# A change to a kernel

A Trainium2 kernel in Tile. Each change is traced through the code before it is run; then its result is given, and at the end why.

## The inputs

From the reference program:

~~~python
kernel_name = 'mk_prb_d1_jaxref_r4_e43d69'
_drawn_inputs = setup_inputs
def setup_inputs(seed: int=0):
    np.random.seed(seed)
    _w = jnp.asarray
    def _L0_attn_setup():
        import jax, jax.numpy as jnp
        import numpy as np
        import math
        D_MODEL = 256
        NUM_HEADS = 16
        D_HEAD = D_MODEL // NUM_HEADS
        N_FREQ = D_HEAD // 2 + 1
        COMPRESSION_RATIO = 0.5
        def _spectral_filter(t, mask):
            tf = jnp.fft.rfft(t, axis=-1)
            tf = tf * mask
            return jnp.fft.irfft(tf, n=t.shape[-1], axis=-1).astype(t.dtype)
        key = jax.random.key(seed)
        k_x, k_qkv, k_out, k_b, k_m = jax.random.split(key, 5)
        B, S = (2, 512)
        x = jax.random.normal(k_x, (B, S, D_MODEL), dtype=jnp.float32)
        w_qkv = jax.random.normal(k_qkv, (D_MODEL, 3 * D_MODEL), dtype=jnp.float32) / math.sqrt(D_MODEL)
        w_out = jax.random.normal(k_out, (D_MODEL, D_MODEL), dtype=jnp.float32) / math.sqrt(D_MODEL)
        b_out = jax.random.normal(k_b, (D_MODEL,), dtype=jnp.float32) * 0.01
        init_logit = math.log(COMPRESSION_RATIO / (1.0 - COMPRESSION_RATIO))
        mask_logits = init_logit + 0.1 * jax.random.normal(k_m, (N_FREQ,), dtype=jnp.float32)
        return {'x': x, 'w_qkv': w_qkv, 'w_out': w_out, 'b_out': b_out, 'mask_logits': mask_logits}
    _L0_attn_in = _L0_attn_setup()
    def _L0_ffn_setup():
        import jax, jax.numpy as jnp
        import numpy as np
        import math
        BETA = 0.9
        THRESHOLD = 1.0
        NUM_STEPS = 5
        ALPHA = 2.0
        @jax.custom_vjp
        def spike_fn(u):
            return (u > 0).astype(u.dtype)
        def _spike_fwd(u):
            return (spike_fn(u), u)
        def _spike_bwd(u, g):
            s = jnp.pi / 2.0 * ALPHA * u
            return (g * (ALPHA / 2.0) / (1.0 + s * s),)
        spike_fn.defvjp(_spike_fwd, _spike_bwd)
        key = jax.random.key(seed)
        k1, k2, k3 = jax.random.split(key, 3)
        n_embd = 256
        x = jax.random.normal(k1, (4, 512, n_embd), dtype=jnp.float32)
        W_fc = jax.random.normal(k2, (4 * n_embd, n_embd), dtype=jnp.float32) / math.sqrt(n_embd)
        W_proj = jax.random.normal(k3, (n_embd, 4 * n_embd), dtype=jnp.float32) / math.sqrt(4 * n_embd)
        return {'x': x, 'W_fc': W_fc, 'W_proj': W_proj}
    _L0_ffn_in = _L0_ffn_setup()
    _d = {'L0_attn_x': _L0_attn_in['x'], 'L0_attn_w_qkv': _L0_attn_in['w_qkv'], 'L0_attn_w_out': _L0_attn_in['w_out'], 'L0_attn_b_out': _L0_attn_in['b_out'], 'L0_attn_mask_logits': _L0_attn_in['mask_logits'], 'L0_ffn_W_fc': _L0_ffn_in['W_fc'], 'L0_ffn_W_proj': _L0_ffn_in['W_proj']}
    _x0 = _d['L0_attn_x']
    _d['L0_attn_x'] = jax.random.normal(jax.random.fold_in(jax.random.key(seed), 1), (2, 2048, 256), dtype=_x0.dtype)
    del _x0
    return _d
def setup_inputs(seed=0):
    import zlib
    import numpy as np
    out = dict(_drawn_inputs(seed))
    spreads = {}
    factors = {'L0_attn_b_out': 7.009, 'L0_attn_mask_logits': 35.705}
    for name, (base, spread) in spreads.items():
        noise = np.random.default_rng([zlib.crc32(name.encode()), seed]).standard_normal(out[name].shape)
        drawn = base * np.exp(spread * noise) if base else spread * noise
        out[name] = jnp.asarray(drawn.astype(out[name].dtype))
    for name, factor in factors.items():
        out[name] = (out[name] * factor).astype(out[name].dtype)
    return out
~~~

## The kernel

This version passes the check below.

~~~python
from contextlib import ExitStack
import concourse.bass as bass
import concourse.tile as tile
from concourse import mybir
from concourse.bass import ds
from concourse.masks import make_identity
from concourse._compat import with_exitstack
F32 = mybir.dt.float32
F32R = mybir.dt.float32r
BF16 = mybir.dt.bfloat16
I32 = mybir.dt.int32
AF = mybir.ActivationFunctionType
ALU = mybir.AluOpType
AX = mybir.AxisListType
PSUM = bass.MemoryType.PSUM
DRAM = bass.MemoryType.DRAM
P = 128
B, S, D = 2, 2048, 256
H, DH = 16, 16
FF = 4 * D
NBLK = B * S // 512
NFP = FF // 256
VW = H * 17 + 15
EPS = 1e-5
HALF_UP = 65 / 128
MLIMIT_BITS = 0x42000000
@with_exitstack
def tile_spectral_attention_spiking_ffn(
    ctx: ExitStack,
    tc: tile.TileContext,
    x: bass.AP,
    wqk_t: bass.AP,
    wv: bass.AP,
    w_out: bass.AP,
    b_out: bass.AP,
    logits: bass.AP,
    wfc_t: bass.AP,
    wpr_t: bass.AP,
    dft: bass.AP,
    pick: bass.AP,
    blk: bass.AP,
    out: bass.AP,
):
    nc = tc.nc
    V, A, G, T, SP = nc.vector, nc.scalar, nc.gpsimd, nc.tensor, nc.sync
    ORDERED = {T.engine, A.engine, V.engine, G.engine, SP.engine}
    def f(t):
        return t.bitcast(F32)
    const = ctx.enter_context(tc.tile_pool(name="const", bufs=1))
    dram = ctx.enter_context(tc.tile_pool(name="dram", bufs=1, space=DRAM))
    ps2 = ctx.enter_context(tc.tile_pool(name="ps2", bufs=3, space=PSUM))
    ps1 = ctx.enter_context(tc.tile_pool(name="ps1", bufs=1, space=PSUM))
    def psum2():
        return ps2.tile([P, 2, 512], F32, tag="ps2", name="ps2")
    def psum1(tag):
        return ps1.tile([P, 512], F32, tag=tag, name=tag)
    qkd = [dram.tile([2, 4 * P, S], F32, tag=f"qkd{b}", name=f"qkd{b}") for b in range(B)]
    mhl = [dram.tile([H, 2, S], F32, tag=f"mhl{b}", name=f"mhl{b}") for b in range(B)]
    xtd = dram.tile([D, S], F32, tag="xtd", name="xtd")
    resd = dram.tile([B * S, D], F32, tag="resd", name="resd")
    atd = [[dram.tile([H, DH + 1, 1024], F32, tag=f"atd{b}{h}", name=f"atd{b}{h}") for h in range(2)]
           for b in range(B)]
    ident = const.tile([P, P], F32, tag="ident", name="ident")
    make_identity(nc, ident)
    vaug = [const.tile([P, S // P, VW], F32, tag=f"vaug{b}", name=f"vaug{b}") for b in range(B)]
    bias_o = const.tile([P, D], F32, tag="bias_o", name="bias_o")
    wo_h = const.tile([P, 2, D], F32R, tag="wo_h", name="wo_h")
    wo_l = const.tile([P, 2, D], F32R, tag="wo_l", name="wo_l")
    wfc_h = const.tile([P, 2, FF], F32R, tag="wfc_h", name="wfc_h")
    wfc_l = const.tile([P, 2, FF], F32R, tag="wfc_l", name="wfc_l")
    wpr_h = const.tile([P, 8, D], F32R, tag="wpr_h", name="wpr_h")
    wpr_l = const.tile([P, 8, D], F32R, tag="wpr_l", name="wpr_l")
    wl_h = const.tile([32, D], F32R, tag="wl_h", name="wl_h")
    wl_l = const.tile([32, D], F32R, tag="wl_l", name="wl_l")
    wqk_h = const.tile([P, 2, 512], F32R, tag="wqk_h", name="wqk_h")
    wqk_l = const.tile([P, 2, 512], F32R, tag="wqk_l", name="wqk_l")
    wv_h = const.tile([P, 2, D], F32R, tag="wv_h", name="wv_h")
    wv_l = const.tile([P, 2, D], F32R, tag="wv_l", name="wv_l")
    bk = const.tile([P, 64], BF16, tag="bk", name="bk")
    nm = [const.tile([64, 8], F32, tag=f"nm{b}", name=f"nm{b}") for b in range(B)]
    off = [const.tile([64, 4], F32, tag=f"off{b}", name=f"off{b}") for b in range(B)]
    qst = [const.tile([P, 1024], F32R, tag=f"qst{i}", name=f"qst{i}") for i in range(2)]
    kst = [const.tile([P, S], F32R, tag=f"kst{i}", name=f"kst{i}") for i in range(2)]
    wide = ctx.enter_context(tc.tile_pool(name="wide", bufs=6))
    def wide_tile(name):
        return wide.tile([P, 1024], F32, tag="wide", name=name)
    wa = tc.alloc_tile_pool(name="wa", bufs=1)
    wk = tc.alloc_tile_pool(name="wk", bufs=2)
    def load_x(n):
        t = wide_tile("x").rearrange("p (t d) -> p t d", d=D)
        SP.dma_start(t[:], x[n * 512:(n + 1) * 512, :].rearrange("(t p) d -> p t d", p=P))
        return t
    ordered = tc.manual_schedule(engines=ORDERED)
    ordered.__enter__()
    NA = NBLK // 2
    xs = {0: wide_tile("x").rearrange("p (t d) -> p t d", d=D)}
    for t in range(2):
        SP.dma_start(xs[0][:, 2 * t:2 * t + 2, :],
                     x[t * 256:(t + 1) * 256, :].rearrange("(t p) d -> p t d", p=P))
    lg = wa.tile([9, 1], F32, tag="lg", name="lg")
    A.dma_start(lg[:], logits[:])
    pk = wa.tile([9, P], F32, tag="pk", name="pk")
    A.dma_start(pk[:], pick[:])
    gd = wa.tile([P, P], F32, tag="gd", name="gd")
    A.dma_start(gd[:], dft[:])
    wraw = wa.tile([P, 4, D], F32, tag="wraw", name="wraw")
    SP.dma_start(wraw[:], wqk_t.rearrange("(m p) d -> p m d", p=P))
    wvr = wa.tile([P, 2, D], F32, tag="wvr", name="wvr")
    SP.dma_start(wvr[:], wv.rearrange("(c p) n -> p c n", p=P))
    xs[1] = load_x(1)
    bkf = wa.tile([P, 64], F32, tag="bkf", name="bkf")
    A.dma_start(bkf[:], blk[:])
    for n in range(2, NA):
        xs[n] = load_x(n)
    NB = S // 256
    xs[NB] = const.tile([P, 2, D], F32, tag="xnb", name="xnb")
    SP.dma_start(xs[NB][:], x[NB * 256:(NB + 1) * 256, :].rearrange("(t p) d -> p t d", p=P))
    MAGIC = 0x5F3759DF
    def moments(pool, tiles):
        nt = len(tiles)
        st = pool.tile([P, 10, 6], F32, tag="st", name="st")
        mv = pool.tile([P, 10, 2], F32, tag="mv", name="mv")
        sm = pool.tile([P, 4, 10], F32, tag="sm", name="sm")
        steps = []
        for t, xt in enumerate(tiles):
            steps.append(lambda t=t, xt=xt: (V.bn_stats(st[:, t, :], xt),
                                             V.bn_aggr(mv[:, t, :], st[:, t, :])))
        var, rt, t1, nmean = (sm[:, i, 0:nt] for i in range(4))
        def guess():
            V.tensor_scalar(var, mv[:, 0:nt, 1], EPS, None, ALU.add)
            V.tensor_scalar(nmean, mv[:, 0:nt, 0], -1.0, None, ALU.mult)
            V.tensor_scalar(rt.bitcast(I32), var.bitcast(I32), -0.5, float(MAGIC), ALU.mult, ALU.add)
        def refine():
            for _ in range(3):
                V.scalar_tensor_tensor(t1, rt, -0.5, rt, ALU.mult, ALU.mult)
                V.tensor_tensor(t1, t1, var, ALU.mult)
                V.scalar_tensor_tensor(rt, t1, 1.5, rt, ALU.add, ALU.mult)
        def apply(eng=G):
            for t, xt in enumerate(tiles):
                eng.tensor_scalar(xt, xt, nmean[:, t:t + 1], rt[:, t:t + 1], ALU.add, ALU.mult)
        return steps, [guess, refine], apply
    def rows(t):
        return [t[:, i, :] for i in range(t.shape[1])]
    def run(steps):
        for step in steps:
            step()
    xn = xs
    stats, solve0, apply0 = moments(wk, rows(xn[0]))
    run(stats)
    A.activation(lg[:], lg[:], AF.Exp, scale=-1.0)
    V.tensor_scalar(lg[:], lg[:], 1.0, None, ALU.add)
    V.reciprocal(lg[:], lg[:])
    pm = psum1("acc")
    T.matmul(pm[:, 0:1], pk[:], lg[:], start=True, stop=True)
    mg = wa.tile([P, P], F32, tag="mg", name="mg")
    mk = wa.tile([P, 1], F32, tag="mk", name="mk")
    V.tensor_copy(mk[:], pm[:, 0:1])
    V.tensor_scalar(mg[:], gd[:], mk[:], None, ALU.mult)
    pm = psum1("misc")
    T.matmul(pm[:, :P], gd[:], mg[:], start=True, stop=True)
    cf = wa.tile([P, P], F32, tag="cf", name="cf")
    A.copy(cf[:], pm[:, :P])
    run(solve0)
    apply0(V)
    stats, solve1, apply1 = moments(wk, rows(xn[1]))
    run(stats)
    def transpose_x(n, xt):
        pt = psum2()
        for c in range(2):
            for t in range(4):
                T.transpose(pt[:, c, t * P:(t + 1) * P], xt[:, t, c * P:(c + 1) * P], ident[:])
        xh = wk.tile([P, 2, 512], F32R, tag="xh", name="xh")
        xl = wk.tile([P, 2, 512], F32R, tag="xl", name="xl")
        A.copy(xh[:], pt[:])
        V.tensor_tensor(xl[:], pt[:], f(xh[:]), ALU.subtract)
        return xh, xl
    def join(n, xh, xl):
        if n < NA - 2:
            xf = wk.tile([P, 1024], F32, tag="xf", name="xf", bufs=1)
        else:
            xf = wide_tile("xf")
        v = xf.rearrange("p (c t) -> p c t", c=2)
        G.tensor_tensor(v, f(xh[:]), f(xl[:]), ALU.add)
        return v
    def store_x(n, v, eng):
        eng.dma_start(xtd[:, n * 512:(n + 1) * 512].rearrange("(c p) t -> p c t", p=P), v)
    tops = {}
    def qk(n, o, xh, xl, sq, between=None):
        b, blkn = n // 4, n % 4
        pq = psum2()
        for i in range(2):
            m = 2 * o + i
            k = 0
            for c in range(2):
                for w, r in ((wqk_h, xh), (wqk_l, xh), (wqk_h, xl)):
                    T.matmul(pq[:, i, :], w[:, c, m * P:(m + 1) * P], r[:, c, :],
                             start=(k == 0), stop=(k == 5))
                    k += 1
        if between is not None:
            between()
        hi = wk.tile([P, 2, 512], F32R, tag="qh", name="qh")
        lo = wk.tile([P, 2, 512], F32R, tag="ql", name="ql")
        A.activation(sq[:, 2 * o:2 * o + 2, :], pq[:], AF.Square)
        A.copy(hi[:], pq[:])
        V.tensor_tensor(lo[:], pq[:], f(hi[:]), ALU.subtract)
        for part, src in enumerate((hi, lo)):
            SP.dma_start(
                qkd[b][part, o * 256:(o + 1) * 256, blkn * 512:(blkn + 1) * 512].rearrange(
                    "(m p) t -> p m t", p=P), f(src[:]))
    def square_sums(b, n, os, pn, sq):
        for o in os:
            for m in range(2):
                T.matmul(pn[o * 32:(o + 1) * 32, :], bk[:, m * 32:(m + 1) * 32], sq[:, 2 * o + m, :],
                         start=(m == 0), stop=(m == 1))
        rows = slice(os[0] * 32, (os[-1] + 1) * 32)
        V.tensor_reduce(nm[b][rows, n:n + 1], pn[rows, :], AX.X, ALU.max)
    def norms(n, sq):
        pn = psum1("acc")
        square_sums(0, n, (0,) if n == NA - 1 else (0, 1), pn, sq)
        hl = wk.tile([H, 512], F32R, tag="hl", name="hl")
        A.copy(hl[:], pn[0:H, :])
        SP.dma_start(mhl[0][:, 0, n * 512:(n + 1) * 512], f(hl[:]))
    def largest(b, o, n):
        rows = slice(o * 32, (o + 1) * 32)
        V.tensor_reduce(off[b][rows, 0:1], nm[b][rows, 0:n], AX.X, ALU.max)
        pt = psum1("misc")
        T.transpose(pt[0:1, 0:32], off[b][rows, 0:1], ident[rows, rows])
        V.tensor_reduce(off[b][0:1, 1 + o:2 + o], pt[0:1, 0:32], AX.X, ALU.max)
    def key_row(b):
        gt = wide_tile("gt")[0:1, :]
        V.tensor_copy(gt.bitcast(F32R), off[b][0:1, 2:3].to_broadcast([1, 1024]))
        return gt
    def both(b):
        V.tensor_tensor(off[b][0:1, 3:4], off[b][0:1, 1:2], off[b][0:1, 2:3], ALU.add)
    def store_top(b, gt, eng=SP):
        for hf in range(2):
            eng.dma_start(mhl[b][:, 1, hf * 1024:(hf + 1) * 1024].unsqueeze(0),
                          gt.unsqueeze(1).to_broadcast([1, H, 1024]))
    def vproj(n, xh, xl):
        b, blkn = n // 4, n % 4
        pv = psum2()
        for t in range(4):
            k = 0
            for c in range(2):
                for w, r in ((wv_h, xh), (wv_l, xh), (wv_h, xl)):
                    T.matmul(pv[:, t // 2, (t % 2) * D:(t % 2 + 1) * D],
                             r[:, c, t * P:(t + 1) * P], w[:, c, :],
                             start=(k == 0 and t % 2 == 0), stop=(k == 5 and t % 2 == 1),
                             skip_group_check=True)
                    k += 1
            if t == 1:
                yield
        va = vaug[b][:, blkn * 4:(blkn + 1) * 4, :H * 17].rearrange(
            "p t (h d) -> p t h d", d=17)[:, :, :, :DH]
        A.copy(va, pv.rearrange("p a (t h d) -> p (a t) h d", t=2, d=DH))
    groups = [(b, hf, pr) for b in range(B) for hf in range(2) for pr in range(H // 2)]
    def load_offsets(gi, eng=SP):
        b, hf, pr = groups[gi]
        for i in range(2):
            eng.dma_start(f(qst[gi % 2][i * 64 + 48:i * 64 + 50, :]),
                          mhl[b][2 * pr + i, :, hf * 1024:(hf + 1) * 1024])
    def stack_queries(dst, src, eng):
        for part, o, n in ((0, 0, 2), (1, 2 * DH, 1)):
            v = src(part).unsqueeze(0)
            eng.dma_start(f(dst[o:o + n * DH, :]), v.to_broadcast([n] + list(v.shape[1:])) if n > 1 else src(part))
    def stack_keys(dst, src, eng):
        eng.dma_start(f(dst[0:2 * DH, :]), src(slice(0, 2)))
        eng.dma_start(f(dst[2 * DH:3 * DH, :]), src(0))
    def load_queries(gi, eng):
        b, hf, pr = groups[gi]
        for i in range(2):
            r = (2 * pr + i) * DH
            stack_queries(qst[gi % 2][i * 64:(i + 1) * 64, :],
                          lambda part: qkd[b][part, r:r + DH, hf * 1024:(hf + 1) * 1024], eng)
    def load_keys(gi, eng, cols=slice(0, S)):
        b, hf, pr = groups[gi]
        for i in range(2):
            r = 256 + (2 * pr + i) * DH
            stack_keys(kst[gi % 2][i * 64:(i + 1) * 64, cols],
                       lambda part: qkd[b][part, r:r + DH, cols], eng)
    for b in range(B):
        G.memset(vaug[b][:, :, H * 17:], 1.0)
        G.memset(vaug[b][:, :, :H * 17].rearrange("p t (h d) -> p t h d", d=17)[:, :, :, DH], 1.0)
    for i in range(2):
        G.memset(f(qst[i][:]), 0.0)
        G.memset(f(kst[i][:]), -1.0)
    pw = psum2()
    for c in range(2):
        for m in range(4):
            T.matmul(pw[:, c, m * P:(m + 1) * P], wraw[:, m, c * P:(c + 1) * P], cf[:],
                     start=(m == 0), stop=(m == 3), skip_group_check=True)
    A.copy(wqk_h[:], pw[:])
    V.tensor_tensor(wqk_l[:], pw[:], f(wqk_h[:]), ALU.subtract)
    xt = transpose_x(0, xn.pop(0))
    A.copy(wv_h[:], wvr[:])
    G.tensor_tensor(wv_l[:], wvr[:], f(wv_h[:]), ALU.subtract)
    V.tensor_copy(bk[:], bkf[:])
    run(solve1)
    apply1()
    sqs, xhl, xfs = {}, {}, {}
    late = []
    def all_keys():
        square_sums(0, NA - 1, (1,), psum1("acc"), sqs[NA - 1])
        late.append(vproj(NA - 2, *xhl[NA - 2]))
        next(late[0])
        largest(0, 1, NA)
        late.append(key_row(0))
        for i in range(2):
            SP.dma_start(f(qst[0][i * 64 + 49:i * 64 + 50, :]), late[1])
    for n in range(NA):
        xhl[n] = xt
        xh, xl = xt
        sqs[n] = wk.tile([P, 4, 512], BF16, tag="sq", name="sq")
        qk(n, 1, xh, xl, sqs[n])
        if n > 0:
            norms(n - 1, sqs.pop(n - 1))
        if n + 1 < NA:
            xt = transpose_x(n + 1, xn.pop(n + 1))
        if n < 2:
            stats, solve, apply = moments(wk, rows(xn[n + 2]))
            run(stats)
        qk(n, 0, xh, xl, sqs[n], all_keys if n == NA - 1 else None)
        if n < 2:
            run(solve)
            apply()
        if n == 1:
            load_queries(0, SP)
            load_keys(0, SP, slice(0, 1024))
        if n == 2:
            for i in range(2):
                SP.dma_start(f(qst[0][i * 64 + 48:i * 64 + 49, :]), mhl[0][i:i + 1, 0, 0:1024])
        if n < NA - 2:
            list(vproj(n, xh, xl))
        xfs[n] = join(n, xh, xl)
        if n < NA - 2:
            store_x(n, xfs.pop(n), G)
    next(late[0], None)
    norms(NA - 1, sqs.pop(NA - 1))
    last = vproj(NA - 1, *xhl[NA - 1])
    next(last)
    largest(0, 0, NA)
    both(0)
    store_top(0, late[1])
    next(last, None)
    ordered.__exit__(None, None, None)
    top = nc.values_load(off[0][0:1, 3:4].bitcast(I32))
    wk.release()
    wa.release()
    def exact_maxima(b):
        first = b * len(groups) // B
        q, k = qst[(first + 1) % 2], kst[(first + 1) % 2]
        with tc.tile_pool(name="gp", bufs=1) as gp:
            mx = gp.tile([P, S // P, 2], F32, tag="mx", name="mx")
            mm = gp.tile([P, S // P], F32, tag="mm", name="mm")
            mmh = gp.tile([P, S // P], F32R, tag="mmh", name="mmh")
            mml = gp.tile([P, S // P], F32R, tag="mml", name="mml")
            V.memset(f(q[32:64, :]), 0.0)
            with tc.For_i(0, H, 1) as h:
                stack_keys(k, lambda part: qkd[b][part, ds(h * DH + 256, DH), :], G)
                for hf in range(2):
                    stack_queries(q, lambda part: qkd[b][part, ds(h * DH, DH), hf * 1024:(hf + 1) * 1024], G)
                    for t in range(8):
                        for c in range(2):
                            pp = psum2()
                            for i in range(2):
                                kc = (2 * c + i) * 512
                                T.matmul(pp[:, i, :], q[0:64, t * P:(t + 1) * P], k[0:64, kc:kc + 512],
                                         start=True, stop=True)
                            V.tensor_reduce(mx[:, hf * 8 + t, c:c + 1], pp[:], AX.XY, ALU.max)
                V.tensor_reduce(mm[:], mx[:], AX.X, ALU.max)
                V.tensor_copy(mmh[:], mm[:])
                V.tensor_tensor(mml[:], mm[:], f(mmh[:]), ALU.subtract)
                for c, src in enumerate((mmh, mml)):
                    with nc.allow_non_contiguous_dma(reason="row maxima"):
                        G.dma_start(mhl[b][ds(h, 1), c, :].rearrange("o (t p) -> p (o t)", p=P),
                                     f(src[:]))
        load_offsets(first, G)
    with tc.If(top > MLIMIT_BITS):
        exact_maxima(0)
    wb = ctx.enter_context(tc.tile_pool(name="wb", bufs=2))
    ordered = tc.manual_schedule(engines=ORDERED)
    ordered.__enter__()
    prob, acc = {}, {}
    dve = []
    def scores(k, j):
        gi, c = divmod(k, S // P)
        sc = psum2()
        for i in range(2):
            r = slice(i * 64, (i + 1) * 64)
            T.matmul(sc[:, i, :], kst[gi % 2][r, c * P:(c + 1) * P],
                     qst[gi % 2][r, j * 512:(j + 1) * 512], start=True, stop=True)
        p = wide_tile("prob").rearrange("p (i t) -> p i t", i=2)
        A.activation(p, sc[:], AF.Exp)
        prob[k, j] = p
    def values(k):
        gi, c = divmod(k, S // P)
        b, hf, pr = groups[gi]
        if c == 0:
            acc[gi] = psum1("acc")
        for j in range(2):
            p = prob.pop((k, j))
            for i in range(2):
                ct = 2 * j + i
                h = 2 * pr + i
                T.matmul(acc[gi][ct * 32:(ct + 1) * 32, :], vaug[b][:, c, h * 17:h * 17 + 32],
                         p[:, i, :], start=(c == 0), stop=(c == S // P - 1))
        if c == S // P - 1 and gi + 1 < len(groups):
            o = wb.tile([P, 512], F32, tag="o", name="o", bufs=1)
            V.tensor_copy(o[:], acc.pop(gi)[:])
            for ct in range(4):
                j, i = divmod(ct, 2)
                SP.dma_start(atd[b][hf][2 * pr + i, :, j * 512:(j + 1) * 512],
                             o[ct * 32:ct * 32 + DH + 1, :])
            done.add(gi)
    done, stored = set(), set()
    def spikes(s, y):
        xx = wb.tile([P, 2, D], F32, tag="xx", name="xx", bufs=1)
        SP.dma_start(xx[:], x[s * 256:(s + 1) * 256, :].rearrange("(t p) d -> p t d", p=P))
        xv = xx.rearrange("p t d -> p (t d)")
        n = wb.tile([P, 512], F32, tag="n", name="n", bufs=1)
        st = {"mem": y}
        def first():
            V.tensor_scalar(n[:], y[:], 1.0, None, ALU.is_gt)
        def charge():
            st["u"] = wb.tile([P, 512], F32, tag="u", name="u", bufs=1)
            V.scalar_tensor_tensor(st["u"][:], st["mem"][:], 0.9, y[:], ALU.mult, ALU.add)
        def reset():
            nm = wb.tile([P, 512], F32, tag="mem", name="mem")
            V.scalar_tensor_tensor(nm[:], st["mem"][:], 1.0, st["u"][:], ALU.is_gt, ALU.subtract,
                                   reverse1=True)
            st["mem"] = nm
        def count():
            V.scalar_tensor_tensor(n[:], st["mem"][:], 1.0, n[:], ALU.is_gt, ALU.add)
        def last():
            V.scalar_tensor_tensor(xv, n[:], 0.2, xv, ALU.mult, ALU.add)
        def store():
            V.tensor_tensor(xx[:], xx[:], bias_o.unsqueeze(1).to_broadcast([P, 2, D]), ALU.add)
            SP.dma_start(resd[s * 256:(s + 1) * 256, :].rearrange("(t p) d -> p t d", p=P), xx[:])
            stored.add(s)
        return [first] + [charge, reset, count] * 4 + [last, store]
    def load_xt(s):
        t = wb.tile([P, 2, 256], F32, tag="xt", name="xt")
        SP.dma_start(t[:], xtd[:, s * 256:(s + 1) * 256].rearrange("(c p) t -> p c t", p=P))
        return t
    def split(t):
        xh = wb.tile([P, 2, 256], F32R, tag="xh", name="xh", bufs=1)
        xl = wb.tile([P, 2, 256], F32R, tag="xl", name="xl", bufs=1)
        G.tensor_scalar(xh[:], t[:], 1.0, 0.0, ALU.mult, ALU.add)
        G.tensor_tensor(xl[:], t[:], f(xh[:]), ALU.subtract)
        return xh, xl
    def load_rows(s):
        t = wb.tile([P, 2, 256], F32, tag="xt", name="xt")
        SP.dma_start(t[:], x[s * 256:(s + 1) * 256, :].rearrange("(t p) d -> p t d", p=P))
        normalize_rows(s, t, 2)
        return t
    def normalize_rows(s, t, wait):
        steps, solve, apply = moments(wb, rows(t))
        dve.extend([lambda: None] * wait + steps + solve + [apply, lambda: normal.add(s)])
    xtn, normal = {NB: xn.pop(NB)}, set()
    normalize_rows(NB, xtn[NB], 0)
    def fetch(s):
        if s is not None:
            xtn[s] = load_rows(s) if s >= NB else load_xt(s)
    def project(w_h, w_l, o, xh, xl, bank):
        for i in range(2):
            k = 0
            fo = (2 * o + i) * P
            for c in range(2):
                for w, r in ((w_h, xh), (w_l, xh), (w_h, xl)):
                    T.matmul(bank[:, i * 256:(i + 1) * 256], w[:, c, fo:fo + P], r[:, c, :],
                             start=(k == 0 and i == 0), stop=(k == 5 and i == 1),
                             skip_group_check=True)
                    k += 1
                if c == 0 or i == 0:
                    yield 3, False
    def qkv(s):
        while s not in normal:
            yield 0, True
        raw = xtn.pop(s)
        n = s - NB
        tk = slice(n * 256, (n + 1) * 256)
        pt = psum1("misc")
        for c in range(2):
            for t in range(2):
                T.transpose(pt[:, (2 * c + t) * P:(2 * c + t + 1) * P], raw[:, t, c * P:(c + 1) * P],
                            ident[:])
        xh = wb.tile([P, 2, 256], F32R, tag="xh", name="xh", bufs=1)
        xl = wb.tile([P, 2, 256], F32R, tag="xl", name="xl", bufs=1)
        V.tensor_copy(xh.rearrange("p a b -> p (a b)"), pt[:])
        V.tensor_tensor(xl.rearrange("p a b -> p (a b)"), pt[:], f(xh.rearrange("p a b -> p (a b)")),
                        ALU.subtract)
        yield 4, True
        sq = wb.tile([P, 4, 256], BF16, tag="sq", name="sq", bufs=1)
        for o in range(2):
            pq = psum1("misc")
            yield from project(wqk_h, wqk_l, o, xh, xl, pq)
            hi = wb.tile([P, 2, 256], F32R, tag="qh", name="qh")
            lo = wb.tile([P, 2, 256], F32R, tag="ql", name="ql")
            V.tensor_copy(hi.rearrange("p a b -> p (a b)"), pq[:])
            V.tensor_tensor(lo.rearrange("p a b -> p (a b)"), pq[:],
                            f(hi.rearrange("p a b -> p (a b)")), ALU.subtract)
            G.tensor_tensor(sq[:, 2 * o:2 * o + 2, :], f(hi[:]), f(hi[:]), ALU.mult)
            for part, src in enumerate((hi, lo)):
                SP.dma_start(qkd[1][part, o * 256:(o + 1) * 256, tk].rearrange("(m p) t -> p m t", p=P),
                             f(src[:]))
            yield 3, True
        pv = psum1("misc")
        for t in range(2):
            k = 0
            for c in range(2):
                for w, r in ((wv_h, xh), (wv_l, xh), (wv_h, xl)):
                    T.matmul(pv[:, t * D:(t + 1) * D], r[:, c, t * P:(t + 1) * P], w[:, c, :],
                             start=(k == 0 and t == 0), stop=(k == 5 and t == 1),
                             skip_group_check=True)
                    k += 1
                if c == 0 or t == 0:
                    yield 3, False
        va = vaug[1][:, 2 * n:2 * n + 2, :H * 17].rearrange("p t (h d) -> p t h d", d=17)[:, :, :, :DH]
        V.tensor_copy(va, pv.rearrange("p (t h d) -> p t h d", t=2, d=DH))
        yield 3, True
        pn = psum1("misc")
        square_sums(1, n, (0, 1), pn[:, 0:256], sq)
        hl = wb.tile([H, 256], F32R, tag="hl", name="hl", bufs=1)
        V.tensor_copy(hl[:], pn[0:H, 0:256])
        SP.dma_start(mhl[1][:, 0, tk], f(hl[:]))
        yield 2, True
        xtn[s] = (xh, xl)
    def all_offsets():
        for o in range(2):
            largest(1, o, NB)
            yield 1, True
        both(1)
        store_top(1, key_row(1))
        yield 1, True
    def feed_forward(s, nxt):
        if s < NB:
            xtn[s] = split(xtn[s])
        xh, xl = xtn.pop(s)
        fetch(nxt)
        hs = []
        late = None
        for fp in range(NFP):
            ph = psum1("misc")
            yield from project(wfc_h, wfc_l, fp, xh, xl, ph)
            h = wb.tile([P, 512], F32, tag="h", name="h")
            hh = wb.tile([P, 2, 256], F32R, tag=f"hh{fp}", name="hh", bufs=1)
            hl = wb.tile([P, 2, 256], F32R, tag=f"hl{fp}", name="hl", bufs=1)
            V.tensor_scalar(h[:], ph[:], 0.0, None, ALU.max)
            if late is not None:
                late()
            G.tensor_tensor(h[:], h[:], h[:], ALU.mult)
            G.tensor_scalar(hh.rearrange("p a b -> p (a b)"), h[:], 1.0, 0.0, ALU.mult, ALU.add)
            def late(h=h, hh=hh, hl=hl):
                V.tensor_tensor(hl.rearrange("p a b -> p (a b)"), h[:],
                                f(hh.rearrange("p a b -> p (a b)")), ALU.subtract)
            hs.append((hh, hl))
            yield 3, True
        yield from slot()
        yp = psum1("misc")
        for fo in range(8):
            hh, hl = hs[fo // 2]
            for t in range(2):
                for k, (h, w) in enumerate(((hh, wpr_h), (hh, wpr_l), (hl, wpr_h))):
                    T.matmul(yp[:, t * D:(t + 1) * D], h[:, fo % 2, t * P:(t + 1) * P], w[:, fo, :],
                             start=(fo == 0 and k == 0 and t == 0),
                             stop=(fo == 7 and k == 2 and t == 1), skip_group_check=True)
                if fo < 7 or t == 0:
                    yield 3, False
            if fo == 0:
                late()
        y = wb.tile([P, 512], F32, tag="y", name="y", bufs=1)
        V.tensor_copy(y[:], yp[:])
        dve.extend(spikes(s, y))
        yield 3, True
    def load_weights():
        pieces = [(wfc_t[c * P:(c + 1) * P, j * 512:(j + 1) * 512], wfc_h[:, c, j * 512:(j + 1) * 512],
                   wfc_l[:, c, j * 512:(j + 1) * 512], None) for j in range(2) for c in range(2)]
        pieces += [(wpr_t[j * 256:(j + 1) * 256, :], wpr_h[:, 2 * j:2 * j + 2, :],
                    wpr_l[:, 2 * j:2 * j + 2, :], 2) for j in range(4)]
        pieces += [(w_out, wo_h[:], wo_l[:], 2)]
        pieces += [(w_out[D - 32:, :], wl_h[:], wl_l[:], 0)]
        raws = {}
        def start(j):
            if j == len(pieces):
                SP.dma_start(bias_o[:], b_out.partition_broadcast(P))
            if j >= len(pieces):
                return
            src, hi, lo, nf = pieces[j]
            if j < 8:
                raw = wb.tile([P, 2, 256], F32R, tag=f"h{'hl'[j % 2]}{j // 2}", name="wraw", bufs=1)
                raw = f(raw.rearrange("p a b -> p (a b)"))
            else:
                raw = wb.tile([P, 512], F32, tag="h", name="wraw")[:]
            if nf is None:
                pass
            elif nf:
                raw = raw.rearrange("p (c n) -> p c n", c=nf)
                src = src.rearrange("(c p) n -> p c n", p=P)
            else:
                raw = raw[0:32, :D]
            SP.dma_start(raw, src)
            G.tensor_scalar(hi, raw, 1.0, 0.0, ALU.mult, ALU.add)
            raws[j] = raw
        def finish(j):
            src, hi, lo, nf = pieces[j]
            V.tensor_tensor(lo, raws.pop(j), f(hi), ALU.subtract)
            if j == 1:
                for i in range(8, 11):
                    start(i)
        for i in range(8):
            start(i)
        dve.extend([lambda: None] + [lambda j=j: finish(j) for j in range(len(pieces))])
    LAST = (B - 1, 1)
    def load_attention(b, hf, q, at, sm, rs):
        nh = 8 if (b, hf) != LAST else 6
        if nh < 8:
            V.memset(at[nh * DH:, 1, :], 0.0)
            V.memset(sm[nh * DH:, 1, :], 1.0)
        tk = slice(q * 256, (q + 1) * 256)
        for c, n in ((0, 8), (1, nh)):
            src = atd[b][hf][c * 8:c * 8 + n, :, tk]
            SP.dma_start(at[:n * DH, c, :], src[:, 0:DH, :])
            SP.dma_start(sm[:n * DH, c, :], src[:, DH:DH + 1, :].to_broadcast([n, DH, 256]))
        row = b * S + hf * 1024 + q * 256
        SP.dma_start(rs[:], resd[row:row + 256, :].rearrange("(t p) d -> p t d", p=P))
    def normalize(at, sm, ah, al):
        return [
            lambda: V.reciprocal(sm[:], sm[:]),
            lambda: V.tensor_tensor(at[:], at[:], sm[:], ALU.mult),
            lambda: V.tensor_copy(ah, at[:]),
            lambda: V.tensor_tensor(al, at[:], f(ah), ALU.subtract),
        ]
    fin = {}
    def out_proj(b, hf, q, ah, al, rs, po):
        for t in range(2):
            k = 0
            for c in range(2):
                for a, w in ((ah, wo_h), (ah, wo_l), (al, wo_h)):
                    T.matmul(po[:, t * D:(t + 1) * D], a[:, c, t * P:(t + 1) * P], w[:, c, :],
                             start=(k == 0 and t == 0), stop=(k == 5 and t == 1),
                             skip_group_check=True)
                    k += 1
                if t == 0 or c == 0:
                    yield 3, False
        rv = rs.rearrange("p t d -> p (t d)")
        V.tensor_tensor(rv, po, rv, ALU.add)
        if (b, hf) == LAST:
            fin[q] = rs
        else:
            row = b * S + hf * 1024 + q * 256
            SP.dma_start(out[row:row + 256, :].rearrange("(t p) d -> p t d", p=P), rs[:])
        yield 3, True
    outs = [(b, hf, q) for b in range(B) for hf in range(2) for q in range(4) if (b, hf) != LAST]
    coming, ready = [], []
    def prepare():
        if not outs or coming or ready:
            return
        b, hf, q = outs[0]
        if groups.index((b, hf, H // 2 - 1)) not in done or (b * 2 + hf) * 4 + q not in stored:
            return
        at = wb.tile([P, 2, 256], F32, tag="at", name="at", bufs=1)
        sm = wb.tile([P, 2, 256], F32, tag="smb", name="sm", bufs=1)
        rs = wb.tile([P, 2, D], F32, tag="rs", name="rs")
        ahl = wb.tile([P, 2, 2, 256], F32R, tag="ahl", name="ahl", bufs=1)
        ah, al = ahl[:, 0], ahl[:, 1]
        load_attention(*outs.pop(0), at, sm, rs)
        item = (b, hf, q, ah, al, rs)
        coming.append(item)
        def arrive():
            coming.remove(item)
            ready.append(item)
        dve[:0] = [lambda: None] * 3 + normalize(at, sm, ah, al) + [arrive]
    def slot():
        if ready:
            yield from out_proj(*ready.pop(0), psum1("misc")[:])
        prepare()
    def side():
        order = list(range(NB, 2 * NB)) + list(range(NB))
        load_weights()
        for n, s in enumerate(order):
            if s >= NB:
                yield from qkv(s)
            yield from feed_forward(s, order[n + 1] if n + 1 < len(order) else None)
            yield from slot()
            if s == 2 * NB - 1:
                yield from all_offsets()
                reached.add("offsets")
        while outs or coming or ready:
            yield from slot()
            yield 0, True
        while dve or len(groups) - 2 not in done:
            yield 0, True
        parts = []
        for q in range(4):
            at = wb.tile([P, 2, 256], F32, tag=f"hh{q}", name="at", bufs=1)
            sm = wb.tile([P, 2, 256], F32, tag=f"hl{q}", name="sm", bufs=1)
            rs = wb.tile([P, 2, D], F32, tag="rs" if q < 2 else "xt", name="fin")
            load_attention(*LAST, q, at, sm, rs)
            parts.append((at, sm, rs))
        for _ in range(2):
            yield 0, True
        for q, (at, sm, rs) in enumerate(parts):
            ah = wb.tile([P, 2, 256], F32R, tag="qh", name="ah")
            al = wb.tile([P, 2, 256], F32R, tag="ql", name="al")
            for n, step in enumerate(normalize(at, sm, ah[:], al[:])):
                step()
                if n % 2:
                    yield 0, True
            yield from out_proj(*LAST, q, ah, al, rs, psum1("misc")[:])
        reached.add("end")
    LAG = 2
    NPAIR = len(groups) * (S // P)
    reached = set()
    HALF = NPAIR // 2
    stream = side()
    credit = 0.0
    for k in range(NPAIR + LAG):
        gi, c = divmod(k, S // P)
        if k < NPAIR:
            if k == HALF:
                assert "offsets" in reached
                ordered.__exit__(None, None, None)
                top = nc.values_load(off[1][0:1, 3:4].bitcast(I32))
                with tc.If(top > MLIMIT_BITS):
                    exact_maxima(1)
                ordered = tc.manual_schedule(engines=ORDERED)
                ordered.__enter__()
            for j in range(2):
                scores(k, j)
            if k == 0:
                while len(dve) > 1:
                    dve.pop(0)()
                dve[:0] = [lambda: None] * 3
                load_keys(0, SP, slice(1024, S))
                for n in (NA - 2, NA - 1):
                    store_x(n, xfs.pop(n), SP)
            if c == (4 if gi == 0 else 0) and gi + 1 < len(groups):
                assert groups[gi + 1][0] == 0 or "offsets" in reached
                load_queries(gi + 1, SP)
                load_keys(gi + 1, SP)
                load_offsets(gi + 1)
            credit += 5.0 if k < HALF - 16 else 4.0
            while credit > 0 and stream is not None:
                step = next(stream, None)
                if step is None:
                    stream = None
                    break
                credit -= step[0]
                if step[1]:
                    break
        if k >= LAG:
            values(k - LAG)
        for _ in range(1 if 16 <= k < NPAIR - 40 else 2):
            if dve:
                dve.pop(0)()
    while stream is not None and next(stream, None) is not None:
        if dve:
            dve.pop(0)()
    o = wb.tile([P, 512], F32, tag="o", name="o", bufs=1)
    pa = acc.pop(len(groups) - 1)
    tps, ans, pts = [], [], []
    for ch in range(2):
        V.tensor_copy(o[:, ch * 256:(ch + 1) * 256], pa[:, ch * 256:(ch + 1) * 256])
        tps.append(psum2())
        for t in range(2):
            T.transpose(tps[ch][:, 0, t * P:(t + 1) * P], o[:, (2 * ch + t) * P:(2 * ch + t + 1) * P],
                        ident[:])
    for ch in range(2):
        tv = tps[ch][:, 0, :256].rearrange("p (t j i d) -> p t j i d", t=2, j=2, i=2)
        r = wb.tile([P, 2, 2, 2], F32, tag="r", name="r")
        V.reciprocal(r[:], tv[:, :, :, :, DH])
        an = wb.tile([P, 2, 2, 2, DH], F32, tag="an", name="an")
        for j in range(2):
            V.tensor_tensor(an[:, j], tv[:, :, j, :, :DH],
                            r[:, :, j, :].unsqueeze(3).to_broadcast([P, 2, 2, DH]), ALU.mult)
        for j in range(2):
            for t in range(2):
                T.transpose(tps[ch][0:32, 1, (2 * j + t) * P:(2 * j + t + 1) * P],
                            an[:, j, t].rearrange("p i d -> p (i d)"), ident[:])
    lhl = []
    for ch in range(2):
        lh = wb.tile([P, 2, 256], F32R, tag="xh" if ch else "y", name="lh", bufs=1)
        ll = wb.tile([P, 2, 256], F32R, tag="xl" if ch else "xx", name="ll", bufs=1)
        lh, ll = (t.rearrange("p a b -> p (a b)")[0:32] for t in (lh, ll))
        A.copy(lh, tps[ch][0:32, 1, :])
        V.tensor_tensor(ll, tps[ch][0:32, 1, :], f(lh), ALU.subtract)
        lhl.append((lh, ll))
    for ch in range(2):
        lh, ll = lhl[ch]
        po = psum2()
        for j in range(2):
            for t in range(2):
                sl = slice((2 * j + t) * P, (2 * j + t + 1) * P)
                for k, (a, w) in enumerate(((lh, wl_h), (lh, wl_l), (ll, wl_h))):
                    T.matmul(po[:, j, t * D:(t + 1) * D], a[:, sl], w[:],
                             start=(k == 0 and t == 0), stop=(k == 2 and t == 1), skip_group_check=True)
            y = fin[2 * j + ch]
            yv = y.rearrange("p t d -> p (t d)")
            V.tensor_tensor(yv, po[:, j, :], yv, ALU.add)
            row = (B - 1) * S + 1024 + (2 * j + ch) * 256
            SP.dma_start(out[row:row + 256, :].rearrange("(t p) d -> p t d", p=P), y[:])
    ordered.__exit__(None, None, None)
def _constants():
    import numpy as np
    n = np.arange(DH)
    rows, freq = [], []
    for k in range(DH // 2 + 1):
        edge = k in (0, DH // 2)
        rows.append(np.cos(2 * np.pi * k * n / DH) * np.sqrt((1 if edge else 2) / DH))
        freq.append(k)
        if not edge:
            rows.append(np.sin(2 * np.pi * k * n / DH) * np.sqrt(2 / DH))
            freq.append(k)
    dft = np.kron(np.eye(P // DH), np.array(rows)).astype(np.float32)
    pick = np.zeros((DH // 2 + 1, P), np.float32)
    pick[np.tile(freq, P // DH), np.arange(P)] = 0.5
    blk = np.zeros((P, 64), np.float32)
    for i in range(2):
        blk[np.arange(P), i * 40 + np.arange(P) // DH] = HALF_UP
    return dft, pick, blk
def kernel(L0_attn_x, L0_attn_w_qkv, L0_attn_w_out, L0_attn_b_out, L0_attn_mask_logits,
           L0_ffn_W_fc, L0_ffn_W_proj):
    import numpy as np
    import concourse.bacc as bacc
    from concourse.bass_utils import run_bass_kernel_spmd
    dft, pick, blk = _constants()
    c = np.ascontiguousarray
    wqkv = np.asarray(L0_attn_w_qkv)
    arrays = {
        "x": c(np.asarray(L0_attn_x).reshape(B * S, D)),
        "wqk_t": c(wqkv[:, :2 * D].T),
        "wv": c(wqkv[:, 2 * D:]),
        "w_out": c(np.asarray(L0_attn_w_out)),
        "b_out": c(np.asarray(L0_attn_b_out)),
        "logits": c(np.asarray(L0_attn_mask_logits).reshape(DH // 2 + 1, 1)),
        "wfc_t": c(np.asarray(L0_ffn_W_fc).T),
        "wpr_t": c(np.asarray(L0_ffn_W_proj).T),
        "dft": dft,
        "pick": pick,
        "blk": blk,
    }
    nc = bacc.Bacc("TRN2", target_bir_lowering=False, num_devices=1)
    args = [nc.dram_tensor(n, a.shape, F32, kind="ExternalInput").ap() for n, a in arrays.items()]
    args.append(nc.dram_tensor("out", (B * S, D), F32, kind="ExternalOutput").ap())
    with tile.TileContext(nc) as tc:
        tile_spectral_attention_spiking_ffn(tc, *args)
    r = run_bass_kernel_spmd(nc, [arrays], core_ids=[0])
    return r.results[0]["out"].reshape(B, S, D)
~~~

## The check

Each version is built for the chip and then run in the instruction-level simulator with its race detector on. The run must end, and the outputs must be finite and agree with the reference within bounds. A version can fail by a data race, a semaphore race, a deadlock, NaN or inf, wrong values, a read of memory that it has not written, or a refusal by the build. The simulator fills memory that was never written with NaN and refuses most reads of bytes that still belong to an earlier tile. Tile gives a tile its slot at its first write; tiles of one tag take their slots in the order in which the code first writes them, while other ready work may be reordered; a deadlock over slots is found when the kernel is built.

## Change 1, to the kernel above

~~~diff
--- before.py
+++ after.py
@@ -611,18 +611,24 @@
             start(i)
         dve.extend([lambda: None] + [lambda j=j: finish(j) for j in range(len(pieces))])
     LAST = (B - 1, 1)
-    def load_attention(b, hf, q, at, sm, rs):
-        nh = 8 if (b, hf) != LAST else 6
-        if nh < 8:
-            V.memset(at[nh * DH:, 1, :], 0.0)
-            V.memset(sm[nh * DH:, 1, :], 1.0)
-        tk = slice(q * 256, (q + 1) * 256)
-        for c, n in ((0, 8), (1, nh)):
-            src = atd[b][hf][c * 8:c * 8 + n, :, tk]
-            SP.dma_start(at[:n * DH, c, :], src[:, 0:DH, :])
-            SP.dma_start(sm[:n * DH, c, :], src[:, DH:DH + 1, :].to_broadcast([n, DH, 256]))
-        row = b * S + hf * 1024 + q * 256
-        SP.dma_start(rs[:], resd[row:row + 256, :].rearrange("(t p) d -> p t d", p=P))
+    fin = {}
+    def first_row(b, hf, q):
+        return b * S + hf * 1024 + q * 256
+    def by_tile(t):
+        return t.rearrange("(t p) d -> p t d", p=P)
+    def load_pieces(pieces, at, sm):
+        for j, (b, hf, q, h0, n) in enumerate(pieces):
+            if n < 8:
+                V.memset(at[n * DH:, j, :], 0.0)
+                V.memset(sm[n * DH:, j, :], 1.0)
+            src = atd[b][hf][h0:h0 + n, :, q * 256:(q + 1) * 256]
+            SP.dma_start(at[:n * DH, j, :], src[:, 0:DH, :])
+            SP.dma_start(sm[:n * DH, j, :], src[:, DH:DH + 1, :].to_broadcast([n, DH, 256]))
+    def load_rest(b, hf, q, tag):
+        rs = wb.tile([P, 2, D], F32, tag=tag, name="rs")
+        row = first_row(b, hf, q)
+        SP.dma_start(rs[:], by_tile(resd[row:row + 256, :]))
+        return rs
     def normalize(at, sm, ah, al):
         return [
             lambda: V.reciprocal(sm[:], sm[:]),
@@ -630,41 +636,63 @@
             lambda: V.tensor_copy(ah, at[:]),
             lambda: V.tensor_tensor(al, at[:], f(ah), ALU.subtract),
         ]
-    fin = {}
-    def out_proj(b, hf, q, ah, al, rs, po):
+    def project_out(po, ah, al, pieces):
         for t in range(2):
-            k = 0
-            for c in range(2):
+            k, last = 0, 3 * len(pieces) - 1
+            for j, c in pieces:
                 for a, w in ((ah, wo_h), (ah, wo_l), (al, wo_h)):
-                    T.matmul(po[:, t * D:(t + 1) * D], a[:, c, t * P:(t + 1) * P], w[:, c, :],
-                             start=(k == 0 and t == 0), stop=(k == 5 and t == 1),
+                    T.matmul(po[:, t * D:(t + 1) * D], a[:, j, t * P:(t + 1) * P], w[:, c, :],
+                             start=(k == 0 and t == 0), stop=(k == last and t == 1),
                              skip_group_check=True)
                     k += 1
-                if t == 0 or c == 0:
+                if t == 0 or k <= last:
                     yield 3, False
+    def add_out(rs, po):
         rv = rs.rearrange("p t d -> p (t d)")
         V.tensor_tensor(rv, po, rv, ALU.add)
-        if (b, hf) == LAST:
-            fin[q] = rs
-        else:
-            row = b * S + hf * 1024 + q * 256
-            SP.dma_start(out[row:row + 256, :].rearrange("(t p) d -> p t d", p=P), rs[:])
+    def out_whole(b, hf, q, rs, ah, al):
+        po = psum1("misc")
+        yield from project_out(po, ah, al, ((0, 0), (1, 1)))
+        add_out(rs, po[:])
+        row = first_row(b, hf, q)
+        SP.dma_start(by_tile(out[row:row + 256, :]), rs[:])
         yield 3, True
+    def out_part(r, c, ah, al):
+        for j in range(2):
+            po = psum1("misc")
+            yield from project_out(po, ah, al, ((j, c),))
+            add_out(fin[2 * r + j], po[:])
+            yield 3, True
     outs = [(b, hf, q) for b in range(B) for hf in range(2) for q in range(4) if (b, hf) != LAST]
+    outs += [(r, 0) for r in range(2)]
     coming, ready = [], []
+    def complete(key):
+        if len(key) == 3:
+            b, hf, q = key
+            return groups.index((b, hf, H // 2 - 1)) in done and first_row(b, hf, q) // 256 in stored
+        r = key[0]
+        return groups.index(LAST + (3,)) in done and all(
+            first_row(*LAST, q) // 256 in stored for q in (2 * r, 2 * r + 1))
     def prepare():
-        if not outs or coming or ready:
+        if coming or ready:
             return
-        b, hf, q = outs[0]
-        if groups.index((b, hf, H // 2 - 1)) not in done or (b * 2 + hf) * 4 + q not in stored:
+        key = next((o for o in outs if complete(o)), None)
+        if key is None:
             return
+        outs.remove(key)
         at = wb.tile([P, 2, 256], F32, tag="at", name="at", bufs=1)
         sm = wb.tile([P, 2, 256], F32, tag="smb", name="sm", bufs=1)
-        rs = wb.tile([P, 2, D], F32, tag="rs", name="rs")
         ahl = wb.tile([P, 2, 2, 256], F32R, tag="ahl", name="ahl", bufs=1)
         ah, al = ahl[:, 0], ahl[:, 1]
-        load_attention(*outs.pop(0), at, sm, rs)
-        item = (b, hf, q, ah, al, rs)
+        if len(key) == 3:
+            load_pieces([key + (0, 8), key + (8, 8)], at, sm)
+            item = out_whole(*key, load_rest(*key, "rs"), ah, al)
+        else:
+            qs = (2 * key[0], 2 * key[0] + 1)
+            load_pieces([LAST + (q, 0, 8) for q in qs], at, sm)
+            for q in qs:
+                fin[q] = load_rest(*LAST, q, "qh" if q < 2 else "ql")
+            item = out_part(*key, ah, al)
         coming.append(item)
         def arrive():
             coming.remove(item)
@@ -672,7 +700,7 @@
         dve[:0] = [lambda: None] * 3 + normalize(at, sm, ah, al) + [arrive]
     def slot():
         if ready:
-            yield from out_proj(*ready.pop(0), psum1("misc")[:])
+            yield from ready.pop(0)
         prepare()
     def side():
         order = list(range(NB, 2 * NB)) + list(range(NB))
@@ -690,23 +718,18 @@
             yield 0, True
         while dve or len(groups) - 2 not in done:
             yield 0, True
-        parts = []
-        for q in range(4):
-            at = wb.tile([P, 2, 256], F32, tag=f"hh{q}", name="at", bufs=1)
-            sm = wb.tile([P, 2, 256], F32, tag=f"hl{q}", name="sm", bufs=1)
-            rs = wb.tile([P, 2, D], F32, tag="rs" if q < 2 else "xt", name="fin")
-            load_attention(*LAST, q, at, sm, rs)
-            parts.append((at, sm, rs))
-        for _ in range(2):
-            yield 0, True
-        for q, (at, sm, rs) in enumerate(parts):
-            ah = wb.tile([P, 2, 256], F32R, tag="qh", name="ah")
-            al = wb.tile([P, 2, 256], F32R, tag="ql", name="al")
-            for n, step in enumerate(normalize(at, sm, ah[:], al[:])):
-                step()
-                if n % 2:
-                    yield 0, True
-            yield from out_proj(*LAST, q, ah, al, rs, psum1("misc")[:])
+        for r in range(2):
+            at, sm, ah, al = (wb.tile([P, 2, 256], F32R if n > 1 else F32, tag=f"h{'hl'[n % 2]}{2 * r + n // 2}",
+                                      name="part", bufs=1) for n in range(4))
+            load_pieces([LAST + (q, 8, 6) for q in (2 * r, 2 * r + 1)], at, sm)
+            dve.extend(([lambda: None] * 3 if r == 0 else []) + normalize(at, sm, ah[:], al[:]) +
+                       [lambda r=r: reached.add(r)])
+            coming.append((r, ah, al))
+        while coming:
+            r, ah, al = coming.pop(0)
+            while r not in reached:
+                yield 0, True
+            yield from out_part(r, 1, ah, al)
         reached.add("end")
     LAG = 2
     NPAIR = len(groups) * (S // P)
@@ -739,7 +762,7 @@
                 load_queries(gi + 1, SP)
                 load_keys(gi + 1, SP)
                 load_offsets(gi + 1)
-            credit += 5.0 if k < HALF - 16 else 4.0
+            credit += 4.8 if k < HALF - 16 else 4.2
             while credit > 0 and stream is not None:
                 step = next(stream, None)
                 if step is None:
~~~

### Trace

1. The diff, hunk by hunk.
 - `load_attention` becomes `load_pieces` and `load_rest`. They touch `at`, `sm`, `rs`, `atd` and `resd`.
 - `out_proj` becomes `project_out`, `add_out`, `out_whole` and `out_part`. They use PSUM tag `misc`, `wo_h`, `wo_l` and `fin`.
 - `outs` gains `(0, 0)` and `(1, 0)`. `prepare` takes the first complete key instead of only `outs[0]`, and `fin[q]` goes to tags `qh` and `ql`.
 - `slot` runs the prepared generator.
 - The tail of `side` uses tags `hh0..hl3` for `at, sm, ah, al`, and puts the normalization in `dve`.
 - Credit per trip goes from 5.0/4.0 to 4.8/4.2.

2. Are the matmul groups in `project_out` whole? With two pieces `last` is 5 and k runs 0 to 5, as before. With one piece `last` is 2: start falls at t=0, k=0 and stop at t=1, k=2. At t=1 columns 256..511 find their written bits cleared by the first start. The Trainium skill (PSUM page) says a matmul without the first flag overwrites where the bit is clear and adds where it is set, so both halves are right.

3. Are the new pieces filled? For `LAST + (q, 8, 6)`, n*DH = 96. The memsets cover partitions 96..127 and the DMAs cover 0..95 of each j. For n = 8 the DMAs cover all 128 partitions. Heads 14 and 15 are left to the tail with `wl_h`. Head coverage is complete.

4. Do `fin` tiles collide in `qh` and `ql`? Each tag has two slots of [P,2,256]. `fin[0]` and `fin[1]` take `qh`; `fin[2]` and `fin[3]` take `ql`. The last `qkv` use is in the first half, while the keys `(r, 0)` wait for group (1,1,3). The old tail users of these tags are gone. This closes. The tail tags for r=0 are hh0, hl0, hh1, hl1 and for r=1 hh2, hl2, hh3, hl3, eight distinct ones. `reached` receives 0 and 1 from `dve`, and the final while loop pops `dve` on every step, so that wait ends.

5. Does 4.8 still reach `"offsets"` by k=240? One `project` yields three times 3, and its caller adds 3: 12. `qkv` costs 4 + 24 + 12 + 2 = 42. `feed_forward` costs 4*12 + 48 = 96. Eight blocks give 1104, and the offsets 3 more: 1107. Credits added for k=0..239 are 1152. Block 15 ends near k=230, the offset breaks take a few trips, and `reached` is set near k=234. Both assertions hold. The first block starts no earlier than before, so `finish(j)` still precedes the weight reads.

6. Question: does the `dve` list still drain between two calls of `spikes`? `spikes` appends 1 + 12 + 2 = 15 closures. Its `y`, `n`, `u` and `xx` have `bufs=1`. The copy `V.tensor_copy(y[:], yp[:])` of the next block is its `y` tile's first write, and `charge` of the old block reads the old `y`. Every `charge` must therefore be emitted before the next copy. Trips 16 <= k < 472 pop one closure each. `prepare` puts 3 + 4 + 1 = 8 closures in front of them.

7. First trips of the second half. After 1107 consumed, block 0 calls `spikes` at 1200 and block 1 at 1296. The slot after block 1 finds block 0 stored and prepares (0,0,0). Block 2 spends 12 on that output in its middle slot, so later periods are 108 credits. That is 108/4.2 = 25.7 trips against 15 + 8 = 23 closures. In these periods the list empties with two or three trips to spare. Before the change the same period was 27 trips.

8. Can a period hold two prepares? In the old code `outs[0]` admitted only the next b=0 output while blocks 0..7 ran, and that block was not yet stored at the middle slot. Now `next((o for o in outs if complete(o)), None)` skips an incomplete head. Key (1,0,0) needs group index 23 in `done` and block 8 in `stored`. Block 8 was stored in the first half. Group 23 is added at k = 23*16 + 15 + 2 = 385.

9. Positions by credit, with k = 239 + (c - 1152)/4.2. Block 2 ends at 1407, block 3 at 1515, block 4 at 1623 and block 5 at 1731, so `spikes(5)` is called at 1728, k about 376. The slot after block 5 prepares (0,1,0), 8 closures. The middle slot of block 6 comes at 1779, k about 388, which is past 385. It runs the ready output to 1791. `prepare` then finds (0,1,1) incomplete, since block 5 is not yet stored, and (1,0,0) complete. It inserts 8 more closures, ahead of what remains of `spikes(5)`.

10. Count for that period: 15 + 8 + 8 = 31 closures. The next call comes at 1836, k about 402, after about 26 pops. About five closures of block 5 remain: the fourth `charge`, `reset`, `count`, `last` and `store`.

11. Does the margin of three trips at k=388 matter? If the middle slot came before 385, the slot after block 6 would prepare a b=0 output and the middle slot of block 7 would take (1,0,0). That period again has 31 closures against about 26 trips, still below k=472. With an output in both slots the period is 120/4.2 = 28.6 trips, also short. Small rounding does not remove the overrun.

12. What follows? The Vector order under `manual_schedule` has the new `y` copy first, and only later the `charge` that reads the old `y`. The one slot of tag `y` is released after all accessors of the old tile. The copy waits for that release, and the release waits for a Vector instruction behind the copy. On SP the new `xx` load likewise stands before the old block's `resd` store, which reads the old `xx` in its single slot. Both are cycles, independent of engine timing.

13. Weighing: the tail, the bank groups and the new tags close. The out-of-order pick in `prepare`, together with 4.2 credits, leaves block 5's closures behind block 6's first write of `y`. The forecast is a slot deadlock found while the kernel is built, before any value or race is examined. The remaining doubt is in the hand count of the stream positions.

Verdict before the run: it deadlocks (chance of passing: 12 in 100).

### Result

The version deadlocked.

~~~text
DeadlockException: Deadlock detected!
Tile y_10446 (needed by I-10447, InstTensorCopy from kernel.py::572) is waiting for a slot of tag 'y' (without tag= or offset=, a tile's tag is its name) of pool 'wb' (bufs=1); all of that tag's slots are held by y_9867.
Tile misc_10467 (needed by I-10468, InstMatmult from kernel.py::644) is waiting for a slot of tag 'misc' (without tag= or offset=, a tile's tag is its name) of pool 'ps1' (bufs=1); all of that tag's slots are held by misc_10232.
Tile xx_10448 (needed by I-10449, InstDMACopy from kernel.py::418) is waiting for a slot of tag 'xx' (without tag= or offset=, a tile's tag is its name) of pool 'wb' (bufs=1); all of that tag's slots are held by xx_9869.
If the tiles on a line above must be live at the same time, raise bufs= for their tag or give some of them another tag.
  line 868, in kernel: with tile.TileContext(nc) as tc:
~~~

## Trying a fix

Steps 10 to 12 found it: y_10446 waits for y_9867, xx_10448 for xx_9869, and misc_10467 for misc_10232, whose copy is stuck. A repair must emit the old block's last `spikes` closure before the next `y` copy; waiting there holds for any mix of outputs and credits.

~~~diff
--- before.py
+++ after.py
@@ -569,4 +569,6 @@
             if fo == 0:
                 late()
+        while s != NB and (s - 1) % (2 * NB) not in stored:
+            yield 0, True
         y = wb.tile([P, 512], F32, tag="y", name="y", bufs=1)
         V.tensor_copy(y[:], yp[:])
~~~

The block before s is s - 1, and before block 0 it is 15. Its `store` closure adds it to `stored` after every read of its `y` and `xx`, so both cycles are gone. Each waiting step ends the stream's turn while `dve` is popped, and no closure needs `misc`. The first half has about 28 trips for 23 closures, so `"offsets"` should not slip. The untried tail and its tags are the remaining risk. Chance of passing: 85 in 100.

The patched version passed the check.

The pass confirms that holding the `y` copy until the previous block is in `stored` removes the deadlock; the patched version was not run on a chip. It cures the fault, keeping the out-of-order pick and the new credits, and gives up stream progress in trips where closures lag. The wait asks a little more than the two cycles need: only the last `charge` must come before the next `y` copy, and `last` and `store` need only come before the next `xx` load. That `misc_10232` is the bank awaiting the stuck copy is likely, as the message names no reader. `prepare` could instead hold back while `dve` is long.

## Why change 1 failed

Under `manual_schedule` an engine keeps the order in which the code emits its instructions, so a deferred reader of a `bufs=1` tile must not be emitted behind that tag's next first write on the same engine, nor behind anything that waits for that write. Nothing in the code enforced this. Only the pace did: `outs[0]` admitted one output per period, so the queued closures fitted the trips. The new pick in `prepare` removed that limit.

On a chip. The build stops while the instructions are being ordered, so no program exists and nothing reaches a chip.

The trace in hindsight. The forecast was right. Steps 6 to 10 decided it, and they hold: 15 closures, 8 per `prepare`, 25.7 trips, and the second `prepare` from the out-of-order pick. Step 12 named both the `y` and the `xx` cycle, and the message shows both. It does not name the block pair, so block 5 against block 6 stays likely rather than shown. The assertions of step 5 held, since the kernel's code ran to its end before the instructions were ordered. The first run left steps 2 to 4 on the bank groups, the tail and the new tags untested; the patched version keeps those lines and passed.

To carry over. When a change lets a scheduler pick work out of order or alters its pace, count the closures queued per period against the pops per period. On an ordered engine, a deferred reader of a `bufs=1` tile must not stand behind that tag's next first write, or behind an instruction that waits for it. A wait on that condition holds where a count of trips may not.
